# A change to a kernel

A Trainium2 kernel in Tile. Each change is traced through the code before it is run; then its result is given, and at the end why.

## The inputs

The reference program's inputs, by name, type and shape:

~~~text
x: float32 [4096, 512]
adj: int32 [4096, 4096]
L0_gnn_W: float32 [8, 512, 64]
L0_gnn_a: float32 [8, 128, 1]
L1_gnn_W1: float32 [8, 512, 64]
L1_gnn_a1: float32 [8, 128]
L1_gnn_Wo: float32 [512, 512]
L1_gnn_ao: float32 [1024]
L1_gnn_lin1_w: float32 [512, 1024]
L1_gnn_lin1_b: float32 [1024]
L1_gnn_lin2_w: float32 [1024, 512]
L1_gnn_lin2_b: float32 [512]
~~~

## The kernel

This version passes the check below. Parts that the changes do not touch are left out, as marked.

~~~python
import math
from contextlib import ExitStack
import concourse.bass as bass
import concourse.tile as tile
from concourse import mybir
from concourse.bass import ts
from concourse.masks import make_identity
from concourse._compat import with_exitstack
F32 = mybir.dt.float32
BF16 = mybir.dt.bfloat16
I32 = mybir.dt.int32
U8 = mybir.dt.uint8
I8 = mybir.dt.int8
AF = mybir.ActivationFunctionType
OP = mybir.AluOpType
AX = mybir.AxisListType
PSUM = bass.MemoryType.PSUM
DRAM = bass.MemoryType.DRAM
P = 128
N = 4096
F = 512
NT = N // P
NB = 512
NBLK = N // NB
NJ = NB // P
FC = F // P
G = 2
MG = 8
HID = 1024
HC = HID // P
ALPHA = 0.2
EPS = 1e-5
BIAS = -127.0
HS = 8
DM = 64
HN = P // 2
GC = 6
GB = 5
WIDE = 12
GT = 4
RATE = 0.00195312 / (sum((i + 1) ** -0.5 for i in range(N)) / N) ** 2
def rate(n, j):
    return min(1.0, RATE / math.sqrt((n + 1) * (j + 1)))
def tail(lam, k):
    p = math.exp(-lam)
    for i in range(k):
        p *= lam / (i + 1)
    total = 0.0
    for i in range(k, k + 60):
        total += p
        p *= lam / (i + 1)
    return total
# ... lines 53 to 82 left out
def parts():
    cuts = [0, 256, 1024, 2304, N]
    out = [Part(0, a, b, b == N) for a, b in zip(cuts, cuts[1:])]
    return out + [Part(t, 0, N, True) for t in range(1, NT)]
class Stage:
    def __init__(self, name, heads, dim, dest_first):
        self.name, self.heads, self.dim, self.dest_first = name, heads, dim, dest_first
        self.aug = heads > 1
        self.width = dim + 1 if self.aug else dim
# ... lines 92 to 109 left out
):
    nc = tc.nc
    st0 = Stage("l0", 8, 64, dest_first=False)
    st1 = Stage("l1", 8, 64, dest_first=True)
    st2 = Stage("l2", 1, 512, dest_first=True)
    const = ctx.enter_context(tc.tile_pool(name="const", bufs=1))
    dram = ctx.enter_context(tc.tile_pool(name="dram", bufs=1, space=DRAM))
    ident = const.tile([P, P], F32, name="ident")
    make_identity(nc, ident)
    ones = const.tile([P, P], F32, name="ones")
    nc.gpsimd.memset(ones, 1.0)
    eps = const.tile([P, 1], F32, name="eps")
    nc.gpsimd.memset(eps, EPS)
    mask_d = dram.tile([N, N], U8, name="mask_d")
    mask_t_d = dram.tile([NBLK, P, NT, NB], I8, name="mask_t_d")
    x1_d = dram.tile([N, F], F32, name="x1_d")
    for st in (st0, st1, st2):
        hs = st.heads
        st.h_d = dram.tile([N, hs * st.width], F32, name=f"h_{st.name}")
        st.d_row = dram.tile([hs * NT, P], F32, name=f"drow_{st.name}")
        st.u_row = dram.tile([hs * NT, P], F32, name=f"urow_{st.name}")
        st.v_row = dram.tile([hs * NT, P], F32, name=f"vrow_{st.name}")
        st.s = const.tile([P, hs, NT], F32, name=f"s_{st.name}")
        st.d = const.tile([P, hs, NT], F32, name=f"d_{st.name}")
        st.d2 = const.tile([P, hs, NT], F32, name=f"d2_{st.name}")
    def row_of(rows, h, lo, n):
        flat = rows.rearrange("a b -> (a b)")
        return flat[h * N + lo : h * N + lo + n].partition_broadcast(P)
    def load_projection(pool, st, w, a):
        hs, dm = st.heads, st.dim
        w_sb = pool.tile([P, FC, hs, dm], F32, name=f"w_{st.name}")
        for c in range(FC):
            nc.sync.dma_start(w_sb[:, c], w[:, ts(c, P), :].rearrange("k f o -> f k o"))
        wa = pool.tile([P, FC, 2, hs], F32, name=f"wa_{st.name}")
        with tc.tile_pool(name=f"wload_{st.name}", bufs=2) as wp:
            for side in range(2):
                ab = wp.tile([P, hs, dm], F32, name="ab")
                nc.sync.dma_start(ab, a[:, ts(side, dm)].partition_broadcast(P))
                at = side if st.dest_first else 1 - side
                for c in range(FC):
                    prod = wp.tile([P, hs, dm], F32, name="prod")
                    nc.vector.tensor_mul(prod, w_sb[:, c], ab)
                    nc.vector.tensor_reduce(wa[:, c, at, :], prod, AX.X, OP.add)
        return w_sb, wa
    def project(sb, ps, st, proj, src, t):
        w_sb, wa = proj
        hs, dm = st.heads, st.dim
        xt = sb.tile([P, FC, P], F32, name="xt")
        pt = ps.tile([P, FC, P], F32, name="pt")
# ... lines 159 to 161 left out
        ph = ps.tile([P, hs, dm], F32, name="ph")
        for c in range(FC):
            nc.tensor.matmul(ph, xt[:, c, :], w_sb[:, c], start=(c == 0), stop=(c == FC - 1))
        pa = ps.tile([P, 2, hs], F32, name="pa")
        for c in range(FC):
            nc.tensor.matmul(pa, xt[:, c, :], wa[:, c], start=(c == 0), stop=(c == FC - 1))
        h_sb = sb.tile([P, hs, st.width], F32, name="h_sb")
# ... lines 169 to 174 left out
    def to_rows(sb, ps, cols, rows, hs):
        flat = cols.rearrange("p h t -> p (h t)")
        total = hs * NT
        for lo in range(0, total, P):
            n = min(P, total - lo)
            pr = ps.tile([P, P], F32, name="pr")
            nc.tensor.transpose(pr[:n, :], flat[:, lo : lo + n], ident)
            rsb = sb.tile([P, P], F32, name="rsb")
            nc.vector.tensor_copy(rsb[:n, :], pr[:n, :])
            nc.sync.dma_start(rows[lo : lo + n, :], rsb[:n, :])
    def row_shifts(st, first):
        hs = st.heads
        with tc.tile_pool(name=f"mx_{st.name}", bufs=1) as big, tc.tile_pool(
            name=f"mx2_{st.name}", bufs=2
        ) as sb, tc.tile_pool(name=f"mxp_{st.name}", bufs=2, space=PSUM) as ps:
# ... lines 190 to 192 left out
            for h in range(hs):
                t = big.tile([P, N], F32, name=f"db{h}")
                nc.sync.dma_start(t, row_of(st.d_row, h, 0, N))
                lo = big.tile([P, 1], F32, name=f"dmin{h}")
# ... lines 197 to 200 left out
            mx = big.tile([P, hs, NT], F32, name="mx")
            for t in range(NT):
                mk = sb.tile([P, N], U8, name="mk")
                if first:
                    raw = sb.tile([P, N], I32, name="raw")
# ... lines 206 to 210 left out
                for h in range(hs):
                    junk = big.tile([P, N], BF16, name="junk")
# ... lines 213 to 215 left out
            z = big.tile([P, hs, NT], F32, name="z")
            m = big.tile([P, hs, NT], F32, name="m")
            u = big.tile([P, hs, NT], F32, name="u")
            v = big.tile([P, hs, NT], F32, name="v")
# ... lines 220 to 228 left out
    def load_h(pool, st):
        hsb = pool.tile([P, NT, st.heads * st.width], F32, name="hsb")
        q = NT // 4
        for i in range(4):
            nc.sync.dma_start(
                hsb[:, ts(i, q), :],
                st.h_d[i * q * P : (i + 1) * q * P, :].rearrange("(c p) w -> p c w", p=P),
            )
        return hsb
    def column_sums(pool, ps, st, hsb):
        w = st.heads * st.width
        cs = pool.tile([P, w], F32, name="cs")
        step = w if w <= 512 else w // 2
        for lo in range(0, w, step):
            pc = ps.tile([P, step], F32, name="pc")
            for c in range(NT):
                nc.tensor.matmul(
                    pc, ones, hsb[:, c, lo : lo + step], start=(c == 0), stop=(c == NT - 1)
                )
            nc.vector.tensor_copy(cs[:, lo : lo + step], pc)
        return cs
    def load_mask(pool, stage, b, first):
        tiles = []
        for g in range(NT // MG):
            mk = pool.tile([P, MG, NB], I8, name="mkt", bufs=6 if first else 5)
            if first:
                half = MG // 2
                for i in range(2):
                    lo = g * MG + i * half
                    raw = stage.tile([P, half, NB], I32, name="rawt")
# ... lines 259 to 272 left out
    def weights(sb, st, masks, h, b):
        ub = sb.tile([P, NB], F32, name="ub")
        nc.sync.dma_start(ub, row_of(st.u_row, h, b * NB, NB))
        vb = sb.tile([P, NB], F32, name="vb")
        nc.sync.dma_start(vb, row_of(st.v_row, h, b * NB, NB))
        for c in range(0, NT, G):
            lg = sb.tile([P, G, NB], F32, name="lg")
            for i in range(G):
                low = sb.tile([P, NB], F32, name="low")
                nc.scalar.activation(low, vb, AF.Identity, bias=st.d2[:, h, c + i : c + i + 1])
                nc.vector.scalar_tensor_tensor(
                    lg[:, i, :], ub, st.d[:, h, c + i : c + i + 1], low, op0=OP.add, op1=OP.max
                )
            mk = masks[c // MG][:, c % MG : c % MG + G, :]
            nc.vector.scalar_tensor_tensor(lg, lg, 0.0, mk, op0=OP.min, op1=OP.add)
            pw = sb.tile([P, G, NB], F32, name="pw")
            nc.scalar.activation(pw, lg, AF.Exp)
            yield c, pw
    def elu(sb, t):
        ex = sb.tile([P, F], F32, name="ex")
        nc.vector.tensor_scalar_min(ex, t, 0.0)
        nc.scalar.activation(ex, ex, AF.Exp)
        nc.vector.scalar_tensor_tensor(t, ex, -1.0, t, op0=OP.add, op1=OP.max)
    def layernorm(sb, tiles, dst):
        mv = sb.tile([P, NJ, 2], F32, name="mv")
        for j in range(NJ):
            bs = sb.tile([P, 6], F32, name="bs")
            nc.vector.bn_stats(bs, tiles[j])
            nc.vector.bn_aggr(mv[:, j, :], bs)
        sd = sb.tile([P, NJ], F32, name="sd")
        nc.scalar.activation(sd, mv[:, :, 1], AF.Sqrt, bias=eps)
        nc.vector.reciprocal(sd, sd)
        for j in range(NJ):
            nc.vector.tensor_scalar(
                dst[j], tiles[j], mv[:, j, 0:1], sd[:, j : j + 1], op0=OP.subtract, op1=OP.mult
            )
    def heads_attention(st, first, nxt, proj_of, finish):
        hs, dm, w = st.heads, st.dim, st.width
        with ExitStack() as pools:
            big = pools.enter_context(tc.tile_pool(name=f"big_{st.name}", bufs=1))
            proj = load_projection(big, nxt, *proj_of)
            sb = pools.enter_context(tc.tile_pool(name=f"sb_{st.name}", bufs=2))
            wk = pools.enter_context(tc.tile_pool(name=f"wk_{st.name}", bufs=3))
            pacc = pools.enter_context(tc.tile_pool(name=f"acc_{st.name}", bufs=2, space=PSUM))
            ps = pools.enter_context(tc.tile_pool(name=f"ps_{st.name}", bufs=1, space=PSUM))
            hsb = load_h(big, st)
            cs = column_sums(big, ps, st, hsb).rearrange("p (h w) -> p h w", h=hs)
            for b in range(NBLK):
                masks = load_mask(sb, sb, b, first)
                num = big.tile([P, NJ, hs, w], F32, name="num")
                for h in range(hs):
                    acc = pacc.tile([w, NB], F32, name="acc")
# ... lines 325 to 333 left out
                    ot = sb.tile([w, NB], F32, name="ot")
                    nc.scalar.copy(ot, acc)
                    po = pacc.tile([P, NJ, P], F32, name="po")
# ... lines 337 to 339 left out
                o = big.tile([P, NJ, F], F32, name="o")
                for j in range(NJ):
                    nj = num[:, j]
                    none = sb.tile([P, hs], F32, name="none")
                    nc.vector.tensor_scalar(none, nj[:, :, dm], 0.5, None, op0=OP.is_lt)
                    fix = sb.tile([P, hs, w], F32, name="fix")
                    nc.gpsimd.tensor_mul(fix, cs, none[:, :, None].to_broadcast([P, hs, w]))
                    nc.gpsimd.tensor_add(nj, nj, fix)
                    rd = sb.tile([P, hs], F32, name="rd")
# ... lines 349 to 357 left out
    def finish0(sb, o, b):
        for j in range(NJ):
            xr = sb.tile([P, F], F32, name="xr")
            nc.sync.dma_start(xr, x[ts(b * NJ + j, P), :])
            nc.gpsimd.tensor_add(o[:, j, :], o[:, j, :], xr)
        tiles = [o[:, j, :] for j in range(NJ)]
        layernorm(sb, tiles, tiles)
        for j in range(NJ):
            nc.sync.dma_start(x1_d[ts(b * NJ + j, P), :], tiles[j])
    def finish1(sb, o, b):
        for j in range(NJ):
            elu(sb, o[:, j, :])
    with tc.tile_pool(name="pre1", bufs=1) as big, tc.tile_pool(name="pre", bufs=3) as sb, \
            tc.tile_pool(name="prep", bufs=2, space=PSUM) as ps:
        proj = load_projection(big, st0, w0, a0)
        for t in range(NT):
            xr = sb.tile([P, F], F32, name="xr")
            nc.sync.dma_start(xr, x[ts(t, P), :])
            project(sb, ps, st0, proj, xr, t)
    row_shifts(st0, first=True)
# ... lines 378 to 380 left out
    st = st2
    row_shifts(st, first=False)
    with tc.tile_pool(name="big_l2", bufs=1) as big, tc.tile_pool(name="sb_l2", bufs=2) as sb, \
            tc.tile_pool(name="wk_l2", bufs=2) as wk, \
            tc.tile_pool(name="acc_l2", bufs=1, space=PSUM) as pacc, \
            tc.tile_pool(name="ps_l2", bufs=1, space=PSUM) as ps:
        hsb = load_h(big, st)
        l1w = big.tile([P, FC, HID], F32, name="l1w")
        nc.sync.dma_start(l1w, lin1_w.rearrange("(c p) o -> p c o", p=P))
        l2w = big.tile([P, HC, F], F32, name="l2w")
        nc.sync.dma_start(l2w, lin2_w.rearrange("(c p) o -> p c o", p=P))
        l1b_r = big.tile([HC, P], F32, name="l1b_r")
        nc.sync.dma_start(l1b_r, lin1_b.rearrange("(c p) -> c p", p=P))
        l1b = big.tile([P, HC], F32, name="l1b")
        pb = ps.tile([P, HC], F32, name="pc")
        nc.tensor.transpose(pb, l1b_r, ident[:HC, :HC])
        nc.vector.tensor_copy(l1b, pb)
        l2b = big.tile([P, F], F32, name="l2b")
        nc.sync.dma_start(l2b, lin2_b.partition_broadcast(P))
        pcs = ps.tile([P, FC], F32, name="p1")
# ... lines 401 to 406 left out
        cs = big.tile([P, FC], F32, name="cs")
        nc.vector.tensor_copy(cs, pcs)
        for b in range(NBLK):
            masks = load_mask(sb, None, b, False)
            acc = [pacc.tile([P, NB], F32, name=f"acc{c}") for c in range(FC)]
            total = sb.tile([P, G, NB], F32, name="total")
# ... lines 413 to 423 left out
            den = pacc.tile([P, NB], F32, name="den")
            for i in range(G):
                nc.tensor.matmul(den, ones, total[:, i, :], start=(i == 0), stop=(i == G - 1))
            none = sb.tile([P, NB], F32, name="none")
            nc.vector.tensor_scalar(none, den, 0.5, None, op0=OP.is_lt)
            rd = sb.tile([P, NB], F32, name="rd")
            nc.vector.scalar_tensor_tensor(rd, none, float(N), den, op0=OP.mult, op1=OP.add)
            nc.vector.reciprocal(rd, rd)
            ht = big.tile([P, FC, NB], F32, tag="ht", name="ht")
# ... lines 433 to 439 left out
            hid = big.tile([P, HC, NB], F32, name="hid")
            for k in range(HC):
                p1 = ps.tile([P, NB], F32, name="p1")
# ... lines 443 to 447 left out
            y = big.tile([P, NJ, F], F32, tag="ht", name="y")
            for j in range(NJ):
                xr = sb.tile([P, F], F32, name="xr")
                nc.sync.dma_start(xr, x1_d[ts(b * NJ + j, P), :])
                nc.gpsimd.tensor_add(xr, xr, l2b)
                p2 = ps.tile([P, F], F32, name="pc")
# ... lines 454 to 480 left out
):
# ... lines 482 to 489 left out
    const = ctx.enter_context(tc.tile_pool(name="sconst", bufs=1))
    dram = ctx.enter_context(tc.tile_pool(name="sdram", bufs=1, space=DRAM))
    ident = const.tile([P, P], F32, name="s_ident")
    make_identity(nc, ident)
    ident_b = const.tile([P, P], BF16, name="s_identb")
    nc.vector.tensor_copy(ident_b, ident)
    ones = const.tile([P, 1], F32, name="s_ones")
    nc.gpsimd.memset(ones, 1.0)
    eps = const.tile([P, 1], F32, name="s_eps")
    nc.gpsimd.memset(eps, EPS)
    iota_n = const.tile([P, HN], F32, name="iota_n")
    nc.gpsimd.iota(iota_n, [[1, HN]], base=0, channel_multiplier=0, allow_small_or_imprecise_dtypes=True)
    half = const.tile([P, 2], F32, name="half")
# ... lines 503 to 505 left out
    idx = const.tile([P, total, 2], I32, name="idx")
    nl = const.tile([P, total, 2], F32, name="nl")
    s1 = const.tile([P, total * P], BF16, name="s1")
    class Stage2:
        def __init__(self, name, heads, dim, dest_first):
            self.name, self.heads, self.dim, self.dest_first = name, heads, dim, dest_first
            self.row = F + heads
            self.table = dram.tile([N + 1, self.row], F32, name=f"table_{name}")
            self.s = const.tile([P, NT, heads], F32, name=f"ss_{name}")
            self.s3 = const.tile([P, NT, 2, 3, heads], BF16, name=f"s3_{name}")
            self.xparts = const.tile([P, FC, NT], F32, name=f"xparts_{name}")
    st0 = Stage2("t0", 8, 64, dest_first=False)
    st1 = Stage2("t1", 8, 64, dest_first=True)
    st2 = Stage2("t2", 1, 512, dest_first=True)
    x1_d = dram.tile([N, F], F32, name="sx1_d")
    def load_projection(pool, st, w, a):
        hs, dm = st.heads, st.dim
        st.w = pool.tile([P, FC, hs, dm], F32, name=f"sw_{st.name}")
        for c in range(FC):
            nc.sync.dma_start(st.w[:, c], w[:, ts(c, P), :].rearrange("k f o -> f k o"))
        st.wa = pool.tile([P, FC, 2, hs], F32, name=f"swa_{st.name}")
        with tc.tile_pool(name=f"swload_{st.name}", bufs=2) as wp:
            for side in range(2):
                ab = wp.tile([P, hs, dm], F32, name="sab")
                nc.sync.dma_start(ab, a[:, ts(side, dm)].partition_broadcast(P))
                at = side if st.dest_first else 1 - side
                for c in range(FC):
                    prod = wp.tile([P, hs, dm], F32, name="sprod")
                    nc.gpsimd.tensor_mul(prod, st.w[:, c], ab)
                    nc.vector.tensor_reduce(st.wa[:, c, at, :], prod, AX.X, OP.add)
    def project_in(sb, ps, st, src, t):
        hs, dm = st.heads, st.dim
        pt = ps.tile([P, FC, P], F32, name="pt")
        for c in range(FC):
            nc.tensor.transpose(pt[:, c, :], src[:, ts(c, P)], ident)
        xt = sb.tile([P, FC, P], F32, name="xt")
        for c in range(FC):
            nc.scalar.activation(
                xt[:, c, :], pt[:, c, :], AF.Copy, accum_out=st.xparts[:, c, t : t + 1]
            )
        ph = ps.tile([P, hs, dm], F32, name="ph")
        for c in range(FC):
            nc.tensor.matmul(ph, xt[:, c, :], st.w[:, c], start=(c == 0), stop=(c == FC - 1))
        pa = ps.tile([P, 2, hs], F32, name="pa", tag="small")
        for c in range(FC):
            nc.tensor.matmul(pa, xt[:, c, :], st.wa[:, c], start=(c == 0), stop=(c == FC - 1))
        return ph, pa
    def project_out(sb, st, ph, pa, t, n=P):
        hrow = sb.tile([P, F + HS], F32, name="hrow")[:n, : st.row]
        nc.scalar.copy(hrow[:, :F], ph[:n].rearrange("p h d -> p (h d)"))
        nc.vector.tensor_copy(hrow[:, F:], pa[:n, 1, :])
        nc.sync.dma_start(st.table[t * P : t * P + n, :], hrow)
        if t < NT:
            nc.vector.tensor_copy(st.s[:, t, :], pa[:, 0, :])
    def split_s(sb, st, lo, n):
        shape = [P, n, 2, st.heads]
        s2 = sb.tile([P, 8, 2, HS], F32, name="s2")[:, :n, :, : st.heads]
        nc.vector.tensor_tensor(
            s2,
            st.s[:, lo : lo + n, None, :].to_broadcast(shape),
            half[:, None, :, None].to_broadcast(shape),
            op=OP.mult,
        )
        part = st.s3[:, lo : lo + n]
        nc.vector.tensor_copy(part[:, :, :, 0, :], s2)
        nc.vector.tensor_sub(s2, s2, part[:, :, :, 0, :])
        nc.vector.tensor_copy(part[:, :, :, 1, :], s2)
        nc.vector.tensor_sub(part[:, :, :, 2, :], s2, part[:, :, :, 1, :])
    def project_mean(sb, ps, st):
        hs, dm = st.heads, st.dim
        mean = sb.tile([P, FC], F32, name="mean")
        nc.vector.tensor_reduce(mean, st.xparts, AX.X, OP.add)
        nc.vector.tensor_scalar_mul(mean, mean, 1.0 / N)
        ph = ps.tile([P, hs, dm], F32, name="ph")
        for c in range(FC):
            nc.tensor.matmul(ph[:1], mean[:, c : c + 1], st.w[:, c], start=(c == 0), stop=(c == FC - 1))
        pa = ps.tile([P, 2, hs], F32, name="pa", tag="small")
        for c in range(FC):
            nc.tensor.matmul(pa[:1], mean[:, c : c + 1], st.wa[:, c], start=(c == 0), stop=(c == FC - 1))
        project_out(sb, st, ph, pa, NT, 1)
    def edge_constants(big):
        frac = big.tile([64, N], BF16, name="frac")
        nc.gpsimd.memset(frac, 0.0)
        with tc.tile_pool(name="setup", bufs=1) as up:
            it = up.tile([1, N], F32, name="it")
            nc.gpsimd.iota(it, [[1, 64], [0, 64]], base=0, channel_multiplier=0, allow_small_or_imprecise_dtypes=True)
            nc.vector.tensor_scalar_mul(frac[0:1, :], it, 1.0 / 128)
            it2 = up.tile([1, N], F32, name="it2")
            nc.gpsimd.iota(it2, [[0, 64], [1, 64]], base=0, channel_multiplier=0, allow_small_or_imprecise_dtypes=True)
            nc.vector.tensor_scalar_mul(frac[32:33, :], it2, 1.0 / 8192)
        ones_b = big.tile([64, P], BF16, name="ones_b")
        nc.gpsimd.memset(ones_b, 1.0)
        iota_e = big.tile([P, most * P], F32, name="iota_e")
        nc.gpsimd.iota(iota_e, [[1, most * P]], base=0, channel_multiplier=0, allow_small_or_imprecise_dtypes=True)
        iota_k = big.tile([P, kmax], F32, name="iota_k")
        nc.gpsimd.iota(iota_k, [[1, kmax]], base=0, channel_multiplier=0, allow_small_or_imprecise_dtypes=True)
        place = big.tile([P, most], F32, name="place")
        nc.gpsimd.iota(place, [[P, most]], base=0, channel_multiplier=1, allow_small_or_imprecise_dtypes=True)
        row1 = big.tile([P, 2], F32, name="row1")
        nc.gpsimd.iota(row1, [[-HN, 2]], base=1, channel_multiplier=1, allow_small_or_imprecise_dtypes=True)
        nc.vector.tensor_mul(row1, row1, half)
        room = big.tile([P, len(pts)], F32, name="room")
# ... lines 608 to 610 left out
        before = big.tile([P, P], F32, name="before")
# ... lines 612 to 617 left out
    def find_edges(big, sb, ps, pk, constants, beside):
        frac, ones_b, iota_e, iota_k, place, row1, room, before = constants
        over = big.tile([P, 3 * len(pts)], F32, name="over")
        degsum = big.tile([P, 1], F32, name="degsum")
        sg = None
        for v, p in enumerate(pts):
            t = p.t
            if p.lo == 0:
                raw = sb.tile([P, N], I32, name="raw", bufs=2)
                nc.sync.dma_start(raw, adj[ts(t, P), :])
                sg = sb.tile([P, N], BF16, name="sg")
                nc.scalar.activation(sg, raw, AF.Sign)
            size = sum(8 * r for _, _, r in p.segs)
            cand = sb.tile([P, size], F32, name="cand", bufs=1 if t == 0 else 2, tag="cand0" if t == 0 else "cand")
            at = 0
            for w0_ in range(p.lo // 1024 * 1024, p.hi, 1024):
                a, b = max(w0_, p.lo), min(w0_ + 1024, p.hi)
                key = pk.tile([P, 1024], F32, name="key")
# ... lines 636 to 639 left out
                for j, n, r in p.segs:
# ... lines 641 to 643 left out
                    for i in range(r):
                        nc.vector.max(out=cand[:, at : at + 8], in_=part)
                        if i < r - 1:
                            left = sb.tile([P, 256], F32, name="left")[:, :n]
# ... lines 648 to 656 left out
            lst = sb.tile([P, kmax], F32, name="lst")[:, : p.k]
# ... lines 658 to 664 left out
            valid = sb.tile([P, kmax], F32, name="valid")[:, : p.k]
            deg = sb.tile([P, 1], F32, name="deg")
            nc.vector.tensor_scalar(valid, lst, 1.0, 0.0, op0=OP.is_ge, op1=OP.add, accum_out=deg)
            qs = sb.tile([P, kmax + 1], F32, name="qs")[:, : p.k + 1]
# ... lines 669 to 674 left out
            if p.last:
                none = sb.tile([P, 1], F32, name="none")
# ... lines 677 to 681 left out
            prs = ps.tile([P, 1], F32, name="prs", tag="small")
            nc.tensor.matmul(prs, before, deg, start=True, stop=True)
            rs = sb.tile([P, 1], F32, name="rs")
            nc.vector.tensor_copy(rs, prs)
            nc.vector.tensor_scalar_mul(qs[:, p.k :], rs, -1.0)
            end = sb.tile([P, 1], F32, name="end")
# ... lines 688 to 693 left out
            rhs = sb.tile([P, 2 * (2 * kmax + 3)], BF16, name="rhs")[:, : 2 * wd].rearrange(
                "p (h w) -> p h w", h=2
            )
            q2 = sb.tile([P, 2 * (kmax + 1)], F32, name="q2")[:, : 2 * (k + 1)].rearrange(
# ... lines 698 to 710 left out
            ge = sb.tile([P, most * P], BF16, name="ge")[:, : nch * P]
# ... lines 712 to 716 left out
            for lo in range(0, nch, per):
                m = min(per, nch - lo)
                pl = ps.tile([P, m, 2, wd], F32, name="pl")
# ... lines 720 to 729 left out
                kk = sb.tile([P, most, 2], F32, name="kk")[:, :m]
# ... lines 731 to 737 left out
                sel = sb.tile([P, 256], F32, name="sel")[:, : m * 2 * k].rearrange("p (m k) -> p m k", k=k)
# ... lines 739 to 744 left out
                own = sb.tile([P, 512], F32, name="own")[:, : m * 4 * k].rearrange(
# ... lines 746 to 753 left out
                src = sb.tile([P, most * 2], F32, name="src")[:, : 2 * m]
# ... lines 755 to 758 left out
        worst = big.tile([P, 1], F32, name="worst")
        nc.vector.tensor_reduce(worst, over, AX.X, OP.max)
        nc.vector.tensor_scalar(worst, worst, 1.0, None, op0=OP.is_ge)
        pf = ps.tile([P, 1], F32, name="prs", tag="small")
        nc.tensor.matmul(pf[:1], worst, ones, start=True, stop=True)
        nc.vector.tensor_copy(flag, pf[:1])
    class Unit:
        def __init__(self, t, c0, pairs, hn):
            self.t, self.c0, self.pairs, self.hn = t, c0, pairs, hn
            self.n = pairs * hn
            self.first = self.last = False
        def pick(self, a, base=0):
            return a[:, self.c0 - base : self.c0 - base + self.pairs, : self.hn]
    def units_of(order):
        units = []
        for t in order:
            own = []
            for p in pts:
                if p.t == t:
                    small = min(p.chunks)
                    for a, b, hn in ((0, small, 2), (small, p.pairs, 1)):
                        steps = math.ceil((b - a) * hn / GC)
                        cuts = [a + (b - a) * i // steps for i in range(steps + 1)] if steps else []
                        own += [Unit(t, p.first + i, j - i, hn) for i, j in zip(cuts, cuts[1:])]
            own[0].first = own[-1].last = True
            units += own
        return units
    def pairs_of(t):
        own = [p for p in pts if p.t == t]
        return own[0].first, sum(p.pairs for p in own)
    class Attention:
        def __init__(self, st, gp, wk, pacc, ps):
            self.st, self.gp, self.wk, self.pacc, self.ps = st, gp, wk, pacc, ps
            self.s, self.ls, self.acc, self.den, self.seen = {}, {}, {}, {}, {}
        def gather(self, u):
            u.g = self.gp.tile([P, GC, F + HS], F32, name="g")
            for k in range(u.n):
                i, h = divmod(k, u.hn)
                nc.gpsimd.indirect_dma_start(
                    out=u.g[:, k, : self.st.row],
                    out_offset=None,
                    in_=self.st.table[:, :],
                    in_offset=bass.IndirectOffsetOnAxis(ap=idx[:, u.c0 + i, h : h + 1], axis=0),
                    bounds_check=N,
                    oob_is_err=False,
                )
        def spread(self, t):
            st, hs = self.st, self.st.heads
            base, pairs = pairs_of(t)
            wide = pairs > WIDE
            for name, of in (("s", self.s), ("ls", self.ls)):
                of[t] = self.wk.tile(
                    [P, widest if wide else WIDE, 2, hs], F32, name=f"{name}{hs}",
                    tag=f"{name}w" if wide else name, bufs=1 if wide else 3,
                )[:, :pairs]
            for lo in range(0, pairs, 10):
                m = min(10, pairs - lo)
                pss = self.ps.tile([P, 10, 2, 3, hs], F32, name="pss", tag="small")
                for i in range(m):
                    nc.tensor.matmul(
                        pss[:, i].rearrange("p g a h -> p (g a h)"),
                        s1[:, ts(base + lo + i, P)],
                        st.s3[:, t].rearrange("p g a h -> p (g a h)"),
                        start=True, stop=True,
                    )
                nc.vector.tensor_reduce(
                    self.s[t][:, lo : lo + m].rearrange("p m g h -> p (m g) h"),
                    pss[:, :m].rearrange("p m g a h -> p (m g) h a"),
                    AX.X, OP.add,
                )
            flat = self.s[t].rearrange("p m g h -> p (m g h)")
            nc.vector.scalar_tensor_tensor(
                self.ls[t].rearrange("p m g h -> p (m g h)"), flat, ALPHA, flat, op0=OP.mult, op1=OP.max
            )
        def weights(self, u):
            hs, base = self.st.heads, pairs_of(u.t)[0]
            z = self.wk.tile([P, GC, hs], F32, name="z")[:, : u.n]
            zz = z.rearrange("p (m g) h -> p m g h", g=u.hn)
            d = u.g[:, : u.n, F : self.st.row].rearrange("p (m g) h -> p m g h", g=u.hn)
            nc.vector.tensor_add(zz, u.pick(self.s[u.t], base), d)
            nc.vector.scalar_tensor_tensor(z, z, ALPHA, z, op0=OP.mult, op1=OP.max)
            nc.vector.tensor_sub(zz, zz, u.pick(self.ls[u.t], base))
            u.w = self.wk.tile([P, GC, hs], F32, name="w")
            nc.scalar.activation(u.w[:, : u.n], z, AF.Exp)
            if hs > 1:
                u.wp = self.ps.tile([P, GC, hs], F32, name="wp", bufs=2)
                nc.scalar.activation(u.wp[:, : u.n], z, AF.Exp)
        def add(self, u):
            hs, n = self.st.heads, u.n
            if u.first:
                self.acc[u.t] = self.pacc.tile([P, F], F32, name="acc")
                self.den[u.t] = self.pacc.tile([P, hs], F32, name="den", bufs=1)
                left = [sum(p.chunks[h] for p in pts if p.t == u.t) for h in range(2)]
                self.seen[u.t] = [0, 0], left
            sm = self.wk.tile([P, GC, HN], F32, name="sm")
            node = u.pick(nl)
            if hs > 1:
                shape = [P, u.pairs, u.hn, HN]
                nc.vector.tensor_tensor(
                    sm[:, :n].rearrange("p (m g) n -> p m g n", g=u.hn),
                    iota_n[:, None, None, :].to_broadcast(shape),
                    node[:, :, :, None].to_broadcast(shape),
                    op=OP.is_equal,
                )
            else:
                for k in range(n):
                    i, h = divmod(k, u.hn)
                    nc.vector.tensor_scalar(
                        sm[:, k], iota_n, node[:, i, h : h + 1], u.w[:, k], op0=OP.is_equal, op1=OP.mult
                    )
            seen, left = self.seen[u.t]
            flags = []
            for k in range(n):
                h = k % u.hn
                seen[h] += 1
                flags.append((seen[h] == 1, seen[h] == left[h]))
            def sums(out_, rows):
                for k, (first, stop) in enumerate(flags):
                    h = k % u.hn
                    nc.tensor.matmul(out_[h * HN : (h + 1) * HN], sm[:, k], rows(k), start=first, stop=stop)
            sums(self.den[u.t], (lambda k: u.w[:, k]) if hs > 1 else (lambda k: ones))
            if hs > 1:
                body = u.g[:, :n, :F].rearrange("p n (h w) -> p n h w", h=hs)
                nc.vector.tensor_mul(body, body, u.wp[:, :n, :, None].to_broadcast([P, n, hs, DM]))
            sums(self.acc[u.t], lambda k: u.g[:, k, :F])
        def inverse(self, sb, t):
            self.den[t], den = sb.tile([P, self.st.heads], F32, name="rd"), self.den[t]
            nc.vector.reciprocal(self.den[t], den)
        def normal(self, sb, t):
            o = sb.tile([P, F], F32, name="o")
            acc, rd = self.acc.pop(t), self.den.pop(t)
            if self.st.heads > 1:
                nc.vector.tensor_tensor(
                    o.rearrange("p (h w) -> p h w", w=DM),
                    acc.rearrange("p (h w) -> p h w", w=DM),
                    rd[:, :, None].to_broadcast([P, HS, DM]),
                    op=OP.mult,
                )
            else:
                nc.vector.tensor_scalar(o, acc, rd, None, op0=OP.mult)
            return o
    def elu(sb, o):
        ex = sb.tile([P, F], F32, name="ex")
        nc.scalar.activation(ex, o, AF.Relu, scale=-1.0)
        nc.scalar.activation(ex, ex, AF.Exp, scale=-1.0)
        nc.vector.scalar_tensor_tensor(o, ex, -1.0, o, op0=OP.add, op1=OP.max)
    def layernorm(sb, y):
        bs = sb.tile([P, 6], F32, name="bs")
        nc.vector.bn_stats(bs, y)
        mv = sb.tile([P, 2], F32, name="mv")
        nc.vector.bn_aggr(mv, bs)
        rs = sb.tile([P, 1], F32, name="rstd")
        nc.scalar.activation(rs, mv[:, 1:2], AF.Ln, bias=eps)
        nc.scalar.activation(rs, rs, AF.Exp, scale=-0.5)
        nc.vector.tensor_scalar(y, y, mv[:, 0:1], rs, op0=OP.subtract, op1=OP.mult)
    def heads_layer(gp, wk, sb, pp, st, nxt, fetch, finish):
        order = list(range(NT - 1, -1, -1))
        units = units_of(order)
        with tc.tile_pool(name=f"ha_{st.name}", bufs=2, space=PSUM, reuse_waits="tile") as pacc, \
                tc.tile_pool(name=f"hp_{st.name}", bufs=1, space=PSUM, reuse_waits="tile") as ps, \
                tc.manual_schedule():
            at = Attention(st, gp, wk, pacc, ps)
            extra = {}
            for u in units[:GB]:
                at.gather(u)
            for t in order[:2]:
                at.spread(t)
                extra[t] = fetch(t)
            at.weights(units[0])
            out_ = None
            def emit(out_):
                project_out(pp, nxt, *out_)
                if out_[2] % 8 == 0:
                    split_s(pp, nxt, out_[2], 8)
            ahead = None
            for i, u in enumerate(units):
                if i + 1 < len(units):
                    at.weights(units[i + 1])
                at.add(u)
                if i + GB < len(units):
                    at.gather(units[i + GB])
                if u.last:
                    at.inverse(sb, u.t)
                if out_ is not None:
                    emit(out_)
                    out_ = None
                if u.first:
                    pos = order.index(u.t)
                    if pos + 2 < NT:
                        at.spread(order[pos + 2])
                        extra[order[pos + 2]] = fetch(order[pos + 2])
                    if ahead is not None:
                        o = at.normal(sb, ahead)
                        finish(o, ahead, extra.pop(ahead))
                        out_ = *project_in(pp, ps, nxt, o, ahead), ahead
                    ahead = u.t
            if out_ is not None:
                emit(out_)
            o = at.normal(sb, ahead)
            finish(o, ahead, extra.pop(ahead))
            emit((*project_in(pp, ps, nxt, o, ahead), ahead))
            project_mean(pp, ps, nxt)
    layers = ctx.enter_context(ExitStack())
    late = layers.enter_context(tc.tile_pool(name="late", bufs=1, side="right"))
    with ExitStack() as pools:
        big = pools.enter_context(tc.tile_pool(name="eb", bufs=1))
        load_projection(big, st0, w0, a0)
        constants = edge_constants(big)
        sb = pools.enter_context(tc.tile_pool(name="es", bufs=2))
        ps = pools.enter_context(tc.tile_pool(name="ep", bufs=1, space=PSUM))
        pk = pools.enter_context(tc.tile_pool(name="ek", bufs=2, space=PSUM))
        def beside(t):
            xr = sb.tile([P, F], F32, name="xr")
            nc.sync.dma_start(xr, x[ts(t, P), :])
            project_out(sb, st0, *project_in(sb, ps, st0, xr, t), t)
            if t % 8 == 7:
                split_s(sb, st0, t - 7, 8)
            if t == 8:
                load_projection(late, st1, w1, a1)
            if t == 16:
                load_projection(late, st2, wo, ao)
        find_edges(big, sb, ps, pk, constants, beside)
        project_mean(sb, ps, st0)
    wk = ctx.enter_context(tc.tile_pool(name="lw", bufs=3, reuse_waits="tile"))
    sb = ctx.enter_context(tc.tile_pool(name="ls", bufs=2, reuse_waits="tile"))
    pp = layers.enter_context(tc.tile_pool(name="lp", bufs=2, side="right", reuse_waits="tile"))
    gp = layers.enter_context(tc.tile_pool(name="lg", bufs=GB, side="right", reuse_waits="tile"))
    def fetch0(t):
        xr = sb.tile([P, F], F32, name="xr", bufs=3)
        nc.sync.dma_start(xr, x[ts(t, P), :])
        return xr
    def finish0(o, t, xr):
        nc.vector.tensor_add(o, o, xr)
        layernorm(sb, o)
        nc.sync.dma_start(x1_d[ts(t, P), :], o)
    heads_layer(gp, wk, sb, pp, st0, st1, fetch0, finish0)
    heads_layer(gp, wk, sb, pp, st1, st2, lambda t: None, lambda o, t, _: elu(sb, o))
    layers.close()
    with tc.tile_pool(name="tg", bufs=GT, side="right", reuse_waits="tile") as gp, \
            tc.tile_pool(name="tb", bufs=1, side="right", reuse_waits="tile") as big, \
            tc.tile_pool(name="ta", bufs=2, space=PSUM, reuse_waits="tile") as pacc, \
            tc.tile_pool(name="tp", bufs=1, space=PSUM, reuse_waits="tile") as ps, tc.manual_schedule():
        order = list(range(NT - 1, 0, -1))
        order.insert(NJ + 1, 0)
        blocks = [order[i : i + NJ] for i in range(0, NT, NJ)]
        units = units_of(order)
        at = Attention(st2, gp, wk, pacc, ps)
        for u in units[:GT]:
            at.gather(u)
        l1w = big.tile([P, FC, HID], F32, name="sl1w")
        nc.sync.dma_start(l1w, lin1_w.rearrange("(c p) o -> p c o", p=P))
        l2w = big.tile([P, HC, F], F32, name="sl2w")
        nc.sync.dma_start(l2w, lin2_w.rearrange("(c p) o -> p c o", p=P))
        l1b_r = big.tile([HC, P], F32, name="sl1b_r")
        nc.sync.dma_start(l1b_r, lin1_b.rearrange("(c p) -> c p", p=P))
        l2b = big.tile([P, F], F32, name="sl2b")
        nc.sync.dma_start(l2b, lin2_b.partition_broadcast(P))
        hts, hids, ready = {}, {}, []
        def fold(t):
            o = at.normal(sb, t)
            elu(sb, o)
            pt = ps.tile([P, FC, P], F32, name="pt")
            for c in range(FC):
                nc.tensor.transpose(pt[:, c, :], o[:, ts(c, P)], ident)
            b, j = divmod(order.index(t), NJ)
            if j == 0:
                hts[b] = big.tile([P, FC, NB], F32, name="sht", bufs=2)
            nc.scalar.copy(hts[b][:, :, ts(j, P)], pt)
            if j == NJ - 1:
                per = HC // NJ
                ready.extend((first_dense, b, range(i * per, (i + 1) * per)) for i in range(NJ))
                ready.extend((second_dense, b, i) for i in range(NJ))
        def first_dense(b, ks):
            if 0 in ks:
                hids[b] = big.tile([P, HC, NB], F32, name="shid")
            for k in ks:
                p1 = ps.tile([P, NB], F32, name="p1", bufs=2)
                for c in range(FC):
                    nc.tensor.matmul(
                        p1, l1w[:, c, ts(k, P)], hts[b][:, c, :], start=(c == 0), stop=(c == FC - 1)
                    )
                nc.scalar.activation(hids[b][:, k, :], p1, AF.Relu, bias=l1b[:, k : k + 1])
        def second_dense(b, j):
            t = blocks[b][j]
            xr = sb.tile([P, F], F32, name="xr", bufs=3)
            nc.sync.dma_start(xr, x1_d[ts(t, P), :])
            nc.vector.tensor_add(xr, xr, l2b)
            p2 = ps.tile([P, F], F32, name="p2")
            for k in range(HC):
                nc.tensor.matmul(
                    p2, hids[b][:, k, ts(j, P)], l2w[:, k, :], start=(k == 0), stop=(k == HC - 1)
                )
            nc.vector.tensor_add(xr, p2, xr)
            layernorm(sb, xr)
            nc.sync.dma_start(out[ts(t, P), :], xr)
        for t in order[:2]:
            at.spread(t)
        at.weights(units[0])
        l1b = big.tile([P, HC], F32, name="sl1b")
        pb = ps.tile([P, HC], F32, name="pt")
# ... lines 1059 to 1062 left out
        due, ahead = 0.0, None
# ... lines 1064 to 1095 left out
):
    nc = tc.nc
    keep = ctx.enter_context(tc.tile_pool(name="keep", bufs=1))
    flag = keep.tile([1, 1], I32, name="flag")
# ... lines 1100 to 1103 left out
def kernel(**inputs):
# ... lines 1105 to 1125 left out
    for name, a in host.items():
        a = np.ascontiguousarray(a)
        arrays[f"in_{name}_dram"] = a
        args.append(
            nc.dram_tensor(f"in_{name}_dram", a.shape, mybir.dt.from_np(a.dtype), kind="ExternalInput").ap()
        )
    args.append(nc.dram_tensor("out_0_dram", (N, F), F32, kind="ExternalOutput").ap())
# ... lines 1133 to 1137 left out
~~~

## The check

Each version is built for the chip and then run in the instruction-level simulator with its race detector on. The run must end, and the outputs must be finite and agree with the reference within bounds. A version can fail by a data race, a semaphore race, a deadlock, NaN or inf, wrong values, a read of memory that it has not written, or a refusal by the build. The simulator fills memory that was never written with NaN and refuses most reads of bytes that still belong to an earlier tile. Tile gives a tile its slot at its first write; tiles of one tag take their slots in the order in which the code first writes them, while other ready work may be reordered; a deadlock over slots is found when the kernel is built.

## Change 1, to the kernel above

~~~diff
--- before.py
+++ after.py
@@ -901,16 +901,18 @@
         ex = sb.tile([P, F], F32, name="ex")
         nc.scalar.activation(ex, o, AF.Relu, scale=-1.0)
         nc.scalar.activation(ex, ex, AF.Exp, scale=-1.0)
-        nc.vector.scalar_tensor_tensor(o, ex, -1.0, o, op0=OP.add, op1=OP.max)
+        return lambda: nc.vector.scalar_tensor_tensor(o, ex, -1.0, o, op0=OP.add, op1=OP.max)
     def layernorm(sb, y):
         bs = sb.tile([P, 6], F32, name="bs")
         nc.vector.bn_stats(bs, y)
         mv = sb.tile([P, 2], F32, name="mv")
         nc.vector.bn_aggr(mv, bs)
         rs = sb.tile([P, 1], F32, name="rstd")
-        nc.scalar.activation(rs, mv[:, 1:2], AF.Ln, bias=eps)
-        nc.scalar.activation(rs, rs, AF.Exp, scale=-0.5)
-        nc.vector.tensor_scalar(y, y, mv[:, 0:1], rs, op0=OP.subtract, op1=OP.mult)
+        nc.scalar.activation(rs, mv[:, 1:2], AF.Sqrt, bias=eps)
+        def rest():
+            nc.vector.reciprocal(rs, rs)
+            nc.vector.tensor_scalar(y, y, mv[:, 0:1], rs, op0=OP.subtract, op1=OP.mult)
+        return rest
     def heads_layer(gp, wk, sb, pp, st, nxt, fetch, finish):
         order = list(range(NT - 1, -1, -1))
         units = units_of(order)
@@ -925,12 +927,17 @@
                 at.spread(t)
                 extra[t] = fetch(t)
             at.weights(units[0])
-            out_ = None
-            def emit(out_):
-                project_out(pp, nxt, *out_)
-                if out_[2] % 8 == 0:
-                    split_s(pp, nxt, out_[2], 8)
-            ahead = None
+            def divide(t):
+                o = at.normal(sb, t)
+                return project_, t, o, finish(o, t, extra.pop(t))
+            def project_(t, o, rest):
+                rest()
+                return rows, t, *project_in(pp, ps, nxt, o, t)
+            def rows(t, ph, pa):
+                project_out(pp, nxt, ph, pa, t)
+                if t % 8 == 0:
+                    split_s(pp, nxt, t, 8)
+            ways = []
             for i, u in enumerate(units):
                 if i + 1 < len(units):
                     at.weights(units[i + 1])
@@ -939,24 +946,17 @@
                     at.gather(units[i + GB])
                 if u.last:
                     at.inverse(sb, u.t)
-                if out_ is not None:
-                    emit(out_)
-                    out_ = None
                 if u.first:
                     pos = order.index(u.t)
                     if pos + 2 < NT:
                         at.spread(order[pos + 2])
                         extra[order[pos + 2]] = fetch(order[pos + 2])
-                    if ahead is not None:
-                        o = at.normal(sb, ahead)
-                        finish(o, ahead, extra.pop(ahead))
-                        out_ = *project_in(pp, ps, nxt, o, ahead), ahead
-                    ahead = u.t
-            if out_ is not None:
-                emit(out_)
-            o = at.normal(sb, ahead)
-            finish(o, ahead, extra.pop(ahead))
-            emit((*project_in(pp, ps, nxt, o, ahead), ahead))
+                    if pos > 0:
+                        ways.append((divide, order[pos - 1]))
+                ways = [w for w in (part(*what) for part, *what in ways) if w]
+            ways.append((divide, order[-1]))
+            while ways:
+                ways = [w for w in (part(*what) for part, *what in ways) if w]
             project_mean(pp, ps, nxt)
     layers = ctx.enter_context(ExitStack())
     late = layers.enter_context(tc.tile_pool(name="late", bufs=1, side="right"))
@@ -989,8 +989,11 @@
         return xr
     def finish0(o, t, xr):
         nc.vector.tensor_add(o, o, xr)
-        layernorm(sb, o)
-        nc.sync.dma_start(x1_d[ts(t, P), :], o)
+        norm = layernorm(sb, o)
+        def rest():
+            norm()
+            nc.sync.dma_start(x1_d[ts(t, P), :], o)
+        return rest
     heads_layer(gp, wk, sb, pp, st0, st1, fetch0, finish0)
     heads_layer(gp, wk, sb, pp, st1, st2, lambda t: None, lambda o, t, _: elu(sb, o))
     layers.close()
@@ -1016,7 +1019,7 @@
         hts, hids, ready = {}, {}, []
         def fold(t):
             o = at.normal(sb, t)
-            elu(sb, o)
+            elu(sb, o)()
             pt = ps.tile([P, FC, P], F32, name="pt")
             for c in range(FC):
                 nc.tensor.transpose(pt[:, c, :], o[:, ts(c, P)], ident)
@@ -1049,7 +1052,7 @@
                     p2, hids[b][:, k, ts(j, P)], l2w[:, k, :], start=(k == 0), stop=(k == HC - 1)
                 )
             nc.vector.tensor_add(xr, p2, xr)
-            layernorm(sb, xr)
+            layernorm(sb, xr)()
             nc.sync.dma_start(out[ts(t, P), :], xr)
         for t in order[:2]:
             at.spread(t)
~~~

### Trace

1. The hunks in order.
 - `elu` now returns a lambda holding its last vector op, so `ex` and `o` (pool `ls`, 2 bufs) stay live longer.
 - `layernorm` uses `AF.Sqrt`, and its returned `rest` does the reciprocal of `rs` and the scaling of `y`.
 - `heads_layer` replaces `emit`/`out_`/`ahead` by `divide`, `project_`, `rows` and the list `ways`. This touches tiles `acc`, `rd`, `o`, `xr`, `pt`, `ph`, `pa` (tag `small`) and `hrow`, and the place of the emission relative to `at.spread`.
 - The end of the loop drains `ways`.
 - `finish0` returns `rest` with the DMA to `x1_d`.
 - `fold` and `second_dense` call the returned functions at once.

2. Arithmetic of `layernorm`. The old form was exp(-0.5·ln(var+eps)). The new form is sqrt(var+eps) on ScalarE, then `nc.vector.reciprocal(rs, rs)`. Both give the inverse deviation, and var+eps is at least about 1e-5. All operands are SBUF fp32 tiles. The Trainium skill's ScalarE page itself recommends the VectorE reciprocal together with a Sqrt ACTIVATE. The closures bind `rs`, `mv` and `y` of their own call. Values agree.

3. Are the closures called everywhere? `fold` has `elu(sb, o)()`, and `second_dense` has `layernorm(sb, xr)()`. In `heads_layer`, `finish(...)` returns `rest` for st0 and the lambda for st1, and `project_` calls `rest()` before `project_in` reads `o`. The DMA to `x1_d` follows `norm()`. No caller is left with an unnormalised tile.

4. Python of `ways`. `divide` returns `(project_, t, o, rest)`, `project_` returns `(rows, t, ph, pa)`, and `rows` returns None, which is filtered out. Each comprehension advances each entry by one part, oldest first. For one tile, `divide` runs in iteration k, `project_` in k+1 and `rows` in k+2. The final while loop takes three passes for the last tile, so every tile is projected before `project_mean`. `split_s` fires when `t % 8 == 0`, after that tile's `st.s` write; t descends, so the group t..t+7 is complete.

5. `o` with two slots. Take tiles of one unit each. Iteration i runs `rows` for tile i-3, `project_` for tile i-2, then `divide` for tile i-1. Tile i-1's `o` takes the slot of tile i-3, whose transposes were emitted in iteration i-1. Two slots suffice, and `ex`, `mv` and `rstd` follow the same count. `xr` has 3 bufs. Fetches run ahead at `order[pos+2]`: in iteration i, tile i+2's fetch needs the slot of tile i-1, read by `divide` later in that same iteration. That read is emitted after the fetch, but the write is a DMA on the sync queue.
 Could that block? Sync would wait for vector's `tensor_add(o, o, xr)`. Before that add, vector needs nothing from a sync DMA that follows this fetch. The old loop had the same relative position of fetch and `finish`, and the chain vector → sync has no return edge. For st0, the `x1_d` store of an older tile sits after the fetch in sync order and of the slots gates only the reuse of `o` by a later tile. In iteration i the `o` of tile i-1 needs the slot of tile i-3, whose store was emitted in iteration i-1, before this fetch. Closed.

6. `acc` (2 bufs) and `den` (1 buf). `divide` for the previous tile runs in the iteration where the old `normal` ran. `add` for tile i takes the slot of tile i-2, read in iteration i-1. `inverse` reads `den` in the iteration of `u.last`, before the next tile's `add`. Nothing moves here.

7. `ph` and `pt`, one buffer each. `rows` of tile i-3 reads `ph` before `project_` of tile i-2 writes a new one, by list order. Ordered correctly.

8. Tag `small`, one buffer. `project_in` has `pa = ps.tile([P, 2, hs], F32, name="pa", tag="small")`; `spread` has `pss = self.ps.tile([P, 10, 2, 3, hs], F32, name="pss", tag="small")`. The pool is `hp_` with `bufs=1`. The old loop ran `emit(out_)` before the `if u.first:` block, so `pa` was read before the next `spread` took the slot. In the new loop `rows` runs in the `ways` line, after `at.spread(order[pos + 2])`. Can an iteration with `u.first` come right after a `project_`?

9. Unit counts. A unit covers at most `GC = 6` gathers, so with hn=2 three pairs. `rate` gives rows near 4095 about 257/64 ≈ 4 edges, so 64 rows hold about 257 edges: three chunks of 128, or a little more with margin. That is 1 or 2 units. Near t=16 a row has about 5.6 edges, and a half about 360: 3 to 5 chunks, mostly 2 units. The exact `chunks` lines are left out, but three units at every tile would need at least seven pairs where about three hold the data.

10. By hand with one unit per tile.
 - Iteration 1: spread(order[3]), divide(order[0]).
 - Iteration 2: spread(order[4]), then project_(order[0]) writes `pa` into the only `small` slot.
 - Iteration 3: spread(order[5]) first writes `pss` into that slot; `rows` for order[0], which reads `pa`, is emitted only afterwards.

 With two units: iteration 2 divides, iteration 3 runs `project_`, and iteration 4 is `u.first`, so its spread comes before `rows`. The same collision arises. With three units `rows` falls on a non-first iteration, so only longer tiles escape.

11. Does the wait close a cycle? The pool is inside `tc.manual_schedule()`, so the written order stands. The matmul into `pss` must wait for the release of `pa`. That release needs `nc.vector.tensor_copy(hrow[:, F:], pa[:n, 1, :])` and the copy into `st.s`, both on VectorE. Ahead of them on VectorE sits the `tensor_reduce` of `pss` in the same `spread`, which needs the matmul. The Trainium skill's PSUM page states the VectorE queue is strict FIFO. So matmul waits for copy, copy waits for reduce, reduce waits for matmul. No second slot exists: `acc` 2, `den` 1, `pt`, `ph`, `small` 1 each and `wp` 2 fill the 8 banks.

12. Forecast. Values, names, closures and the other slots hold. The one fault is the emission moved behind `spread` while `pa` and `pss` share a single slot. It is met in the first iterations of the first `heads_layer`, on every schedule, as a slot cycle that the build should report. The residual doubt is only the unseen chunk counts.

Verdict before the run: it deadlocks (chance of passing: 6 in 100).

### Result

The version deadlocked.

~~~text
DeadlockException: Deadlock detected!
Tile xr_5647 (needed by I-5648, InstDMACopy from kernel.py::988) is waiting for a slot of tag 'xr' (without tag= or offset=, a tile's tag is its name) of pool 'ls' (bufs=3); all of that tag's slots are held by xr_5438, xr_5494, xr_5559.
Tile pss_5641 (needed by I-5642, InstMatmult from kernel.py::818) is waiting for a slot of tag 'small' of pool 'hp_t0' (bufs=1); all of that tag's slots are held by pa_5579.
Tile g_5711 (needed by I-5714, InstDMACopy from kernel.py::797) is waiting for a slot of tag 'g' (without tag= or offset=, a tile's tag is its name) of pool 'lg' (bufs=5); all of that tag's slots are held by g_5337, g_5409, g_5465, g_5530, g_5618.
If the tiles on a line above must be live at the same time, raise bufs= for their tag or give some of them another tag.
  line 1136, in kernel: with tile.TileContext(nc) as tc:
~~~

## Trying a fix

Steps 10 and 11 found this: `pss_5641` waits for the single `small` slot of `hp_t0`, held by `pa_5579`. The full `xr` (3) and `g` (5) lines are likely followers. `rows` must precede `at.spread`, while `project_` must stay behind it.

~~~diff
--- before.py
+++ after.py
@@ -947,4 +947,8 @@
                 if u.last:
                     at.inverse(sb, u.t)
+                for part, *what in ways:
+                    if part is rows:
+                        part(*what)
+                ways = [w for w in ways if w[0] is not rows]
                 if u.first:
                     pos = order.index(u.t)
~~~

Every `pa` is now read before the next `spread` writes `pss`, and `project_` writes its `pa` after that `spread` has reduced `pss`. `ph` is also read before its next write, and `divide` keeps its place, so `acc` and `o` stay within two slots. No space is added. The remaining risk is a second cycle hidden by the first, for instance over `xr`, whose fetch waits for the `finish` emitted after it; that chain has no return edge. Chance of passing: 88 in 100.

The patched version passed the check.

The run confirms that the printed cycle is gone and no other shows; the patched version was not run on a chip. The patch cures the fault for the check: the reads of `pa` again precede `spread`, as `emit(out_)` did. It keeps the three parts and gives up only the place of `rows` behind `spread`. The cause's "must" holds only while `pa` and `pss` carry `tag="small"` with one buffer.

## Why change 1 failed

The deciding rule is that a tile waits until its tag has a free slot; the message states it. Under `tc.manual_schedule()` the written order stands, so a read that frees the slot may not be queued behind work that needs the waiting tile. Before the change, `emit(out_)` stood ahead of the `if u.first:` block and read `pa` before the next `spread` asked for its slot.

On a chip. The build stops while the instructions are being ordered, so no program exists and nothing reaches a chip.

The trace in hindsight. The forecast was right, by the right cause. Steps 8, 10 and 11 decided it.

Step 5 holds in that the fetch comes before `finish` in both loops, though in change 1 `project_` and `rows` of older tiles stand between fetch and `divide`. The patched version passed with three `xr` buffers, so that wait closes no cycle of its own; there `rows` stands before the fetch again.

The bank sum in step 11 recounts to 8. Step 9 is false in "three units at every tile would need at least seven pairs": `units_of` cuts the pairs with `hn` 2 and those with `hn` 1 separately, so four of the first and one of the second already make three units. The step also rested on the left-out `chunks` lines and an estimate; the result settles that some tile is short enough. The message does not give the tile's number, so "first iterations" stays open.

To carry over. When a change delays the readers of a tile under `tc.manual_schedule()`, list the other tiles of the same tag that are first written between that tile's write and its delayed read. If these and the tag's older tiles that are then still to be read are together as many as the tag has `bufs`, or more, check that the delayed read is not queued behind work that needs the tile that waits for the slot.
